# A change to a kernel

A Trainium2 kernel in Tile. Each change is traced through the code before it is run; then its result is given, and at the end why.

## The inputs

The reference program's inputs, by name, type and shape:

~~~text
x: float32 [4, 1024, 256]
ctx_768: float32 [4, 77, 192]
L0_attn_w_attn: float32 [768, 256]
L0_attn_w_proj: float32 [256, 256]
L0_xattn_Wq: float32 [256, 1024]
L0_xattn_Wk: float32 [192, 1024]
L0_xattn_Wv: float32 [192, 1024]
L0_xattn_Wo: float32 [1024, 256]
L0_xattn_bo: float32 [256]
L0_ffn_w_gate: float32 [1024, 256]
L0_ffn_w_up: float32 [1024, 256]
L0_ffn_w_down: float32 [256, 1024]
L1_attn_W: float32 [784, 256]
L1_xattn_Wq: float32 [256, 512]
L1_xattn_Wk: float32 [192, 512]
L1_xattn_Wv: float32 [192, 512]
L1_xattn_Wo: float32 [512, 256]
L1_xattn_bo: float32 [256]
L1_ffn_w_gate: float32 [704, 256]
L1_ffn_w_up: float32 [704, 256]
L1_ffn_w_down: float32 [256, 704]
~~~

## The kernel

This version passes the check below. Parts that the changes do not touch are left out, as marked.

~~~python
import math
from collections import deque
from contextlib import ExitStack
import numpy as np
import ml_dtypes
import concourse.bass as bass
import concourse.tile as tile
from concourse import mybir
from concourse._compat import with_exitstack
F32 = mybir.dt.float32
F32R = mybir.dt.float32r
BF = mybir.dt.bfloat16
I32 = mybir.dt.int32
AF = mybir.ActivationFunctionType
ALU = mybir.AluOpType
AX = mybir.AxisListType
PSUM = bass.MemoryType.PSUM
DRAM = bass.MemoryType.DRAM
B, T, C = 4, 1024, 256
NT = T // 128
H = 16
D = 16
NEG = -30000.0
ABS_ACT = (1, 5)
def const_arrays():
    bf = ml_dtypes.bfloat16
    c = {}
    c["ident"] = np.eye(128, dtype=np.float32)
    c["identb"] = np.eye(128).astype(bf)
    q = np.arange(128)[:, None]
    k = np.arange(128)[None, :]
    c["maskb"] = np.where(k > q, NEG, 0.0).astype(bf)
    c["maskTb"] = np.ascontiguousarray(c["maskb"].T)
    c["tri"] = np.where(q <= k, 1.0, 0.0).astype(np.float32)
    dl = np.zeros((2, 96, T))
    dl[:, 0:3] = 1.0
    t = np.arange(T) % 128
    for r in range(63):
        dl[0, 15 + r] = t == r + 1
        dl[1, 15 + r] = t == r + 65
    dl[0, 78] = t >= 64
    c["dl0"] = dl.astype(bf)
    dr = np.zeros((96, 4, 2, 128))
    ind = np.zeros((96, 4, 32))
    for p in range(3):
        for h in range(4):
            dr[3 + p * 4 + h, h] = -1.0
            ind[3 + p * 4 + h, h] = 1.0
    for r in range(63):
        dr[15 + r] = np.where(np.arange(128) % 64 < r + 1, NEG, 0.0)
    dr[78] = NEG
    c["dr0"] = dr.reshape(96, 1024).astype(bf)
    c["ind"] = ind.reshape(96, 128).astype(bf)
    start = 2.0 ** (-(2.0 ** (-(math.log2(H) - 3))))
    sl = np.array([start * start**i for i in range(H)], dtype=np.float32)
    parts = []
    r = sl.astype(np.float64)
    for _ in range(3):
        p = r.astype(bf)
        parts.append(p)
        r = r - p.astype(np.float64)
    pos = np.arange(T)
    hi = (pos // 8 * 8).astype(np.float64)
    lo = (pos % 8).astype(np.float64)
    rq = np.zeros((H, 12, T), np.float64)
    rk = np.zeros((H, 14, T), np.float64)
    for h in range(H):
        r = 0
        for p in parts:
            s = float(p[h])
            for w in (hi, lo):
                rq[h, r], rk[h, r] = s, w
                rq[h, r + 1], rk[h, r + 1] = w, -s
                r += 2
        rk[h, 12:] = 1.0
    c["alq"] = np.ascontiguousarray(rq.reshape(4, 4, 12, 2, 512).transpose(2, 0, 3, 1, 4)).astype(bf)
    c["alk"] = np.ascontiguousarray(rk.transpose(1, 0, 2)).astype(bf)
    return c
NF0, NP0, NS0 = 10, 8, 30
NS1 = (95, 76, 85)
class Kern:
    MAGIC = 12582912.0
    LAG0, LAG1 = 2, 2
    GQ, NQ = (2, 2, 2, 2), (12, 12, 12, 12)
    NW = ((25, 25, 38, 38),) * 4
    def const(self, *names):
        for nm, dt in names:
            t = self.cp.tile([96 if nm == "ind" else 128, 128], dt, name=nm)
            self.nc.sync.dma_start(t, self.c[nm])
            setattr(self, nm, t)
    XU = (("L0_xattn", 0), ("L0_xattn", 1), ("L1_xattn", 0))
    def __init__(self, ctx, tc, ins, out, consts, nb=B):
        self.tc, self.nc = tc, tc.nc
        nc = self.nc
        self.i, self.c, self.out = ins, consts, out
        self.nb = nb
        self.cp = ctx.enter_context(tc.tile_pool(name="cp", bufs=1))
        self.sb = ctx.enter_context(tc.tile_pool(name="sb", bufs=1))
        self.ps = ctx.enter_context(tc.tile_pool(name="ps", bufs=1, space=PSUM))
        self.dr = ctx.enter_context(tc.tile_pool(name="dr", bufs=1, space=DRAM))
        self.n = 0
        self.const(("ident", F32))
        for nm, w, v in (("mhalf", NT, -0.5), ("ones", 128, 1.0), ("eps1", 1, 1e-7), ("magic", 1, self.MAGIC)):
            t = self.cp.tile([128, w], F32, name=nm)
            nc.gpsimd.memset(t, v)
            setattr(self, nm, t)
        self.X = {}
        self.absn = 0
        self.phase, self.turn = 0, {}
        self.xs = {}
        self.ready = {}
        self.w1 = None
        self.drn = 0
    BUFS = {"X": 4, "V": 4, "QS": 2, "KS": 2, "P": 4, "ot": 2, "q4s": 2, "qr": 2, "VsJ": 4, "wst": 2, "E": 2, "kh": 1, "qp": 2, "g_ew": 2}
    BANKS = (
        {"S": (0, 1), "M": (2, 3), "M0": (0, 1, 2, 3), "Q": (2, 3), "U": (0,), "D": (0, 1), "O": (7,), "T": (4, 5, 6), "W": (4, 5, 6)},
        {"S": (0, 1), "Q": (2, 3), "U": (2, 3), "D": (2, 3), "O": (7,), "T": (4, 5, 6), "W": (4, 5, 6), "TB": (0, 1, 2, 3), "WB": (0, 1, 2, 3)},
    )
    XL = {"xX": "yTh", "R2": "yTl", "M0": "WAh", "M1": "WAl", "U0": "qp", "U1": "qp", "E": "V", "xph": "qr", "xpl": "qr"}
    FL = (
        None,
        {"xn": "ot", "xX": "QS", "E": "V", "xph": "y0", "xpl": "y1", "wst": "P", "kh": "KS", "q4s": "VsJ", "ps": 0},
        {"xn": "DL0", "xX": "QS", "E": "V", "xph": "WAh", "xpl": "WAl", "wst": "P", "kh": "yTh", "q4s": "VsJ", "ps": 1},
        {"xn": "DL1", "xX": "KS", "E": "V", "xph": "qp", "xpl": "qp", "wst": "P", "kh": "yTl", "q4s": "VsJ", "ps": 1},
    )
    @staticmethod
    def lane(alt):
        return ("TB", "WB") if (alt or {}).get("ps") else ("T", "W")
    def t(self, shape, dt, tag, alt=None):
        self.n += 1
        tag = (alt or {}).get(tag, tag)
        if tag[0] == "_":
            return self.sb.tile(shape, dt, tag=tag, name=f"s{tag}_{self.n}", bufs=2)
        return self.sb.tile(shape, dt, tag=tag, name=f"{tag}_{self.n}", bufs=self.BUFS.get(tag, 1))
    def p(self, tag):
        self.n += 1
        banks = self.BANKS[self.phase][tag]
        self.turn[banks] = self.turn.get(banks, -1) + 1
        k = banks[self.turn[banks] % len(banks)]
        return self.ps.tile([128, 512], F32, tag=f"B{k}", name=f"{tag}_{self.n}", bufs=1)
    def load_x(self, b, src):
        v = src.rearrange("(g t p) c -> g p t c", g=2, p=128)
        for g in range(2):
            self.X[b, g] = self.t([128, 4, C], F32, "X")
            self.nc.sync.dma_start(self.X[b, g], v[g])
    def store_x(self, b, dst, g, t0=0, n=4):
        v = dst.rearrange("(g t p) c -> g p t c", g=2, p=128)
        self.nc.sync.dma_start(v[g][:, t0 : t0 + n], self.X[b, g][:, t0 : t0 + n])
    def xt(self, b, i):
        return self.X[b, i // 4][:, i % 4, :]
    def split_sb(self, h, l, src, eng=None):
        nc = self.nc
        nc.scalar.activation(h, src, AF.Copy)
        (eng or nc.vector).tensor_tensor(l, src, h.bitcast(F32), ALU.subtract)
    evac_hl = split_sb
    def mm3(self, out, a, b, first=True, last=True):
        nc = self.nc
        seq = []
        for (ah, al), (bh, bl) in zip(a, b):
            seq += [(ah, bh), (ah, bl), (al, bh)]
        for n, (x, y) in enumerate(seq):
            nc.tensor.matmul(out, x, y, start=first and n == 0, stop=last and n == len(seq) - 1)
    def stats(self, x):
        nc = self.nc
        n = x.shape[1]
        st = self.t([128, 4, 6], F32, "_lnst")[:, :n]
        mv = self.t([128, 4, 2], F32, "_lnmv")[:, :n]
        for i in range(n):
            nc.vector.bn_stats(st[:, i, :], x[:, i, :])
        for i in range(n):
            nc.vector.bn_aggr(mv[:, i, :], st[:, i, :])
        rs = self.t([128, 4], F32, "_lnrs")[:, :n]
        v = self.t([128, 4], F32, "_lnv")[:, :n]
        w = self.t([128, 4], F32, "_lnw")[:, :n]
        nc.gpsimd.tensor_scalar(v, mv[:, :, 1], 1e-5, 0.0, ALU.add, ALU.add)
        nc.gpsimd.tensor_tensor(rs, v, self.mhalf[:, :n], ALU.pow)
        nc.gpsimd.tensor_tensor(w, rs, rs, ALU.mult)
        nc.gpsimd.tensor_tensor(w, w, v, ALU.mult)
        nc.gpsimd.tensor_scalar(w, w, -0.5, 1.5, ALU.mult, ALU.add)
        nc.gpsimd.tensor_tensor(rs, rs, w, ALU.mult)
        nc.gpsimd.tensor_scalar(w, mv[:, :, 0], -1.0, 1.0, ALU.mult, ALU.mult)
        return rs, w
    def ln(self, b, g, src=None, t0=0, n=4, alt=None):
        nc = self.nc
        xn = self.t([128, n if alt else 4, C], F32, "xn", alt)[:, :n]
        if src is None:
            x = self.X[b, g][:, t0 : t0 + n]
        else:
            x = xn
            nc.sync.dma_start(x, src.rearrange("(g t p) c -> g p t c", g=2, p=128)[g])
        rs, mb = self.stats(x)
        for i in range(n):
            nc.gpsimd.tensor_scalar(xn[:, i, :], x[:, i, :], mb[:, i : i + 1], rs[:, i : i + 1], ALU.add, ALU.mult)
        return xn
    def xT(self, xn, h, l, tag="T"):
        n = xn.shape[1]
        for c in range(2):
            ps = self.p(tag)
            for j in range(n):
                self.nc.tensor.transpose(ps[:, j * 128 : (j + 1) * 128], xn[:, j, c * 128 : (c + 1) * 128], self.ident)
            self.evac_hl(h[:, c, :], l[:, c, :], ps[:, : n * 128])
    def prep_w(self, src, n, name, scale_cols=None):
        nc = self.nc
        d = self.dr.tile([2, 128, 2, n], F32, name=name)
# ... lines 205 to 216 left out
    def load_w(self, d, n):
        h = self.t([128, 2, n], F32R, "WAh")
        l = self.t([128, 2, n], F32R, "WAl")
        self.nc.sync.dma_start(h.bitcast(F32), d[0])
        self.nc.sync.dma_start(l.bitcast(F32), d[1])
        return h, l
    def qkv(self, src, wd, nw, gl=None, w=None):
# ... lines 224 to 227 left out
        for c in range(2):
            self.n += 1
            dr.append(self.dr.tile([8, 128, T], BF, tag=f"dr{c}", name=f"dr{c}_{self.n}", bufs=2))
        for half in range(2):
            xn = self.ln(None, half, src, alt={"xn": "X"} if self.phase == 0 else None)
            V.append(self.t([128, 4, H * 17 + 15], F32, "V"))
            vv.append(V[half][:, :, 0 : H * 17].rearrange("p t (h e) -> p t h e", e=17))
            nc.gpsimd.memset(V[half][:, :, H * 17 :], 0.0)
            nc.gpsimd.memset(vv[half][:, :, :, 16:17], 1.0)
            h = self.t([128, 2, 512], F32R, "yTh")
            l = self.t([128, 2, 512], F32R, "yTl")
            self.xT(xn, h, l, "Q")
            yield
            hs = slice(half * 512, (half + 1) * 512)
            for c in range(2):
                pt = self.t([128, 6, 512], BF, "qp")
                for s in range(2):
                    ps = self.p("Q")
                    o = s * 256 + c * 128
                    self.mm3(ps, [(wh[:, k, o : o + 128], wl[:, k, o : o + 128]) for k in range(2)], [(h[:, k, :], l[:, k, :]) for k in range(2)])
                    r = self.t([128, 512], F32, "qr")
                    nc.scalar.activation(pt[:, 5 * s], ps, AF.Copy)
                    nc.vector.tensor_tensor(r, ps, pt[:, 5 * s], ALU.subtract)
                    nc.gpsimd.tensor_scalar(pt[:, 1 + 3 * s], r, 1.0, 1.0, ALU.mult, ALU.mult)
                    nc.gpsimd.tensor_tensor(pt[:, 2 + s], r, pt[:, 1 + 3 * s], ALU.subtract)
                    yield
                d = dr[c]
                nc.sync.dma_start(d[1:7, :, hs].rearrange("t p n -> p t n"), pt)
                nc.sync.dma_start(d[0::7, :, hs].rearrange("t p n -> p t n"), pt[:, 0::5])
            n = 256 if gl is None else 272
            for e in range(4):
                ps = self.p("Q")
                i = half * 4 + e
                tk = slice(e * 128, (e + 1) * 128)
                self.mm3(ps[:, :n], [(h[:, k, tk], l[:, k, tk]) for k in range(2)], [(wh[:, k, 512 : 512 + n], wl[:, k, 512 : 512 + n]) for k in range(2)])
                nc.scalar.activation(vv[half][:, e, :, 0:16], ps[:, :256].rearrange("p (h e) -> p h e", h=H), AF.Copy)
                if gl is not None:
                    nc.scalar.activation(gl[:, i, :], ps[:, 256:272], AF.Copy)
                yield
        return V, dr
    def stacks(self, g, dr, alibi):
        nc = self.nc
        QS = self.t([110, 2, 4, 512], BF, "QS")
        KS = self.t([110, 4, T], BF, "KS")
        c, o = g // 2, (g % 2) * 4
        for st, t0 in ((QS, (1, 0)), (KS, (4, 5))):
            for r in range(2):
                v = dr[c][t0[r] : t0[r] + 3].rearrange("t (d h) n -> (t d) h n", h=8)[:, o : o + 4, :]
                if st is KS:
                    nc.sync.dma_start(KS[r * 48 : r * 48 + 48], v)
                else:
                    for a in range(2):
                        nc.sync.dma_start(QS[r * 48 : r * 48 + 48, a], v[:, :, a * 512 : a * 512 + 512])
        if alibi:
            nc.sync.dma_start(QS[96:108], self.c["alq"][:, g])
            nc.sync.dma_start(KS[96:110], self.c["alk"][:, g * 4 : g * 4 + 4, :])
        return QS, KS
    def prep_a0(self):
        self.wa0 = self.prep_w(self.i["L0_attn_w_attn"], 768, "wa0", 256)
        self.const(("identb", BF), ("maskb", BF), ("maskTb", BF))
    def prep_p0(self):
        self.wp0 = self.prep_w(self.i["L0_attn_w_proj"], 256, "wp0")
        self.const(("tri", F32), ("ind", BF))
        yield
    def a0_max(self, st, mt, tag="M"):
        nc = self.nc
        QS, KS = st
        def unit(pieces, diag, out):
            S = self.p(tag)
            n = len(pieces)
            w = pieces[0][3] - pieces[0][2]
            st_ = 512 // n
            Sv = S.rearrange("p (n k) -> p n k", n=n)
            for x, (hh, i, k0, k1) in enumerate(pieces):
                nc.tensor.matmul(Sv[:, x, 0:w], QS[:108, i // 4, hh, i % 4 * 128 : i % 4 * 128 + 128], KS[:108, hh, k0:k1], start=x == 0, stop=not diag and x == n - 1)
            if diag:
                r = self.maskb if n == 1 else self.maskb.unsqueeze(1).to_broadcast([128, n, 128])
                o = Sv[:, 0, w - 128 : w] if n == 1 else Sv[:, :, w - 128 : w]
                nc.tensor.matmul(o, self.identb, r, start=False, stop=True)
            nc.vector.tensor_reduce(out, Sv[:, :, 0:w], AX.X, ALU.max)
        for part in range(2):
            b0 = part * 4
            yield unit([(hh, b0, part * 512, part * 512 + 128) for hh in range(4)], True, mt[:, :, b0])
            for p in range(2):
                yield unit([(p * 2 + e, b0 + 1, part * 512, part * 512 + 256) for e in range(2)], True, mt[:, p * 2 : p * 2 + 2, b0 + 1])
            for i in (2, 3):
                for hh in range(4):
                    yield unit([(hh, b0 + i, part * 512, part * 512 + (i + 1) * 128)], True, mt[:, hh, b0 + i : b0 + i + 1])
            if part == 0:
                self.a0_put_max(st, mt, 0)
        for i in range(4, 8):
            for hh in range(4):
                yield unit([(hh, i, 0, 512)], False, mt[:, hh, 4 + i : 5 + i])
        nc.vector.tensor_tensor(mt[:, :, 4:8], mt[:, :, 4:8], mt[:, :, 8:12], ALU.max)
        self.a0_put_max(st, mt, 1)
    def a0_put_max(self, st, mt, part):
        nc = self.nc
        ps = self.p("M")
        m8 = self.t([128, 4, 4], F32, "_m8")
        nc.vector.tensor_scalar(m8, mt[:, :, part * 4 : part * 4 + 4], -1.0, None, ALU.mult)
        nc.tensor.transpose(ps[:16, :128], m8.rearrange("p h i -> p (h i)"), self.ident)
        pr = self.t([16, 2, 128], BF, "VsJ")
        nc.scalar.activation(pr[:, 0, :], ps[:16, :128], AF.Copy)
        nc.vector.tensor_tensor(pr[:, 1, :], ps[:16, :128], pr[:, 0, :], ALU.subtract)
        for p in range(2):
            nc.sync.dma_start(st[0][108 + p : 109 + p, part].rearrange("o h (i n) -> o (h i) n", n=128), pr[:, p, :])
    def a0_main(self, st, V, y, g, O, pend):
        nc = self.nc
        units = [(c, j) for c in range(4) for j in range(2 * c + 2)]
        def scores(c, j):
            q0 = max(j, 2 * c) * 128
            w = (2 * c + 2) * 128 - q0
            dg = j >= 2 * c
            P = self.t([128, 4, 256], F32, "P")
            for p in range(2):
                S = self.p("S").rearrange("p (h k) -> p h k", h=2)
                for e in range(2):
                    hh = 2 * p + e
                    nc.tensor.matmul(S[:, e, 0:w], st[1][:110, hh, j * 128 : (j + 1) * 128], st[0][:110, q0 // 512, hh, q0 % 512 : q0 % 512 + w], start=e == 0, stop=not dg and e == 1)
                if dg:
                    nc.tensor.matmul(S[:, :, 0:128], self.identb, self.maskTb.unsqueeze(1).to_broadcast([128, 2, 128]), start=False, stop=True)
                nc.scalar.activation(P[:, 2 * p : 2 * p + 2, 256 - w :], S[:, :, 0:w], AF.Exp)
            return P, 256 - w
        def pv(c, j, P, o0):
            if c % 2 == 0 and j == 0:
                O[0] = self.p("O")
            o = (c % 2) * 256
            for hh in range(4):
                h = g * 4 + hh
                nc.tensor.matmul(O[0][hh * 32 : hh * 32 + 32, o + o0 : o + 256], V[j // 4][:, j % 4, h * 17 : h * 17 + 32], P[:, hh, o0:], start=c % 2 == 0 and j == 0, stop=c % 2 == 1 and j == 2 * c + 1)
            if c % 2 == 1 and j == 2 * c + 1:
                self.o_out(O[0], y, g, c // 2)
        for c, j in units:
            pend.append((pv, (c, j) + scores(c, j)))
            if len(pend) > self.LAG0:
                f, a = pend.popleft()
                f(*a)
            yield
    def o_out(self, O, y, g, ch):
        nc = self.nc
        ot = self.t([128, 512], F32, "ot")
        nc.scalar.activation(ot, O, AF.Copy)
        ps = self.p("U")[:, :512]
        for j in range(4):
            nc.tensor.transpose(ps[:, j * 128 : (j + 1) * 128], ot[:, j * 128 : (j + 1) * 128], self.ident)
        pv = ps.rearrange("p (q h e) -> p q h e", q=4, h=4)
        r = self.t([128, 4, 4], F32, "_orec")
        nc.vector.reciprocal(r, pv[:, :, :, 16])
        nc.vector.tensor_tensor(
            y[ch][:, :, g * 64 : (g + 1) * 64].rearrange("p q (h e) -> p q h e", h=4),
            pv[:, :, :, 0:16],
            r.unsqueeze(3).to_broadcast([128, 4, 4, 16]),
            ALU.mult,
        )
    def proj_res(self, b, y):
        nc = self.nc
        w = self.t([128, 2, 2, 256], F32R, "WAh")
        for t in range(2):
            nc.sync.dma_start(w[:, t].bitcast(F32), self.wp0[t])
        for jj in range(4):
            ps = self.p("Q")[:, :512]
            for c in range(2):
                for j in range(2):
                    nc.tensor.transpose(ps[:, (c * 2 + j) * 128 : (c * 2 + j + 1) * 128], y[jj // 2][:, (jj % 2) * 2 + j, c * 128 : (c + 1) * 128], self.ident)
            h = self.t([128, 2, 256], F32R, "yTh")
            l = self.t([128, 2, 256], F32R, "yTl")
            self.evac_hl(h.rearrange("p c n -> p (c n)"), l.rearrange("p c n -> p (c n)"), ps)
            po = self.p("Q")[:, :512]
            for j in range(2):
                s = slice(j * 128, (j + 1) * 128)
                self.mm3(po[:, j * 256 : (j + 1) * 256], [(h[:, k, s], l[:, k, s]) for k in range(2)], [(w[:, 0, k, :], w[:, 1, k, :]) for k in range(2)])
            xs = self.X[b, jj // 2][:, (jj % 2) * 2 : (jj % 2) * 2 + 2, :].rearrange("p t c -> p (t c)")
            nc.vector.tensor_tensor(xs, xs, po, ALU.add)
            yield
    def A0_front(self, b, w=None):
        V, dr = yield from self.qkv(self.i["x"][b], self.wa0, 768, w=w)
        st = self.stacks(0, dr, True)
        mt = self.t([128, 4, 12], F32, "_mt")
        yield from self.a0_max(st, mt, "M0" if b == 0 else "M")
        self.ready[0, b] = V, dr, st
    def A0(self, b, after):
        V, dr, st = self.ready.pop((0, b))
        y = [self.t([128, 4, C], F32, f"y{k}") for k in range(2)]
        def nxt(g, box):
            box.append(self.stacks(g, dr, True))
            mt = self.t([128, 4, 12], F32, "_mt")
            yield from self.a0_max(box[0], mt)
        O, pend = {}, deque()
        for g in range(4):
            box = []
            side = nxt(g + 1, box) if g < 3 else after
            if g == self.GQ[b]:
                side = weave(side, 28, take(after, self.NQ[b]), self.NQ[b])
            yield from weave(self.a0_main(st, V, y, g, O, pend), 20, side, self.NW[b][g])
            if g < 3:
                st = box[0]
        while pend:
            f, a = pend.popleft()
            f(*a)
        self.load_x(b, self.i["x"][b])
        yield from self.proj_res(b, y)
    def prep_ctx(self):
        nc = self.nc
        self.MD, self.UD = [], []
        for u in range(3):
            self.MD.append(self.dr.tile([128, 4, 2, 2, 4, 154], F32, name=f"MD{u}"))
            self.UD.append(self.dr.tile([616, 2, 4, 256], F32, name=f"UD{u}"))
        self.bo = []
        for L in range(2):
            t = self.cp.tile([128, 256], F32, name=f"bo{L}")
            nc.sync.dma_start(t, self.i[f"L{L}_xattn_bo"].partition_broadcast(128))
            self.bo.append(t)
    def load_ctx(self):
        nc = self.nc
        st = self.t([128, 1024], F32, "wst")[:96, : 2 * 308].rearrange("p (c n) -> p c n", c=2)
        nc.sync.dma_start(st, self.i["ctx_768"].rearrange("(c p) n -> p c n", p=96))
        self.cxh = self.t([96, 2, 308], F32R, "E")
        self.cxl = self.t([96, 2, 308], F32R, "E")
        self.split_sb(self.cxh, self.cxl, st)
    def prep_x(self, u):
        nc = self.nc
        L, half = self.XU[u]
        if u != 1:
            self.load_ctx()
        for h2 in range(4):
            o = half * 512 + h2 * 128
            hl = self.t([96, 2, 2, 2, 2, 2, 64], F32R, "xX")
            for n, nm in enumerate(("Wk", "Wv")):
                st = self.t([128, 1024], F32, "wst")[:96, :256].rearrange("p (c n) -> p c n", c=2)
                nc.sync.dma_start(st, self.i[L + "_" + nm][:, o : o + 128].rearrange("(c p) n -> p c n", p=96))
                sv = st.rearrange("p c (h d) -> p (c h) d", d=64).unsqueeze(2).to_broadcast([96, 4, 2, 64])
                self.split_sb(hl[:, n, 0].rearrange("p c h a d -> p (c h) a d"), hl[:, n, 1].rearrange("p c h a d -> p (c h) a d"), sv, nc.gpsimd)
            for n, nm in enumerate(("_Wq", "_Wo")):
                Wst = self.t([128, 2, 256], F32R, "xph" if n == 0 else "xpl")
                s2 = self.t([128, 1024], F32, "wst")[:, :512].rearrange("p (c n) -> p c n", c=2)
                sv = self.i[L + nm][o : o + 128, :].rearrange("(c p) n -> p c n", p=64)
                nc.sync.dma_start(s2[0:64], sv)
                nc.sync.dma_start(s2[64:128], sv)
                if n == 0:
                    nc.gpsimd.tensor_scalar(s2, s2, 0.125, 1.0, ALU.mult, ALU.mult)
                nc.scalar.activation(Wst, s2, AF.Copy)
                nc.gpsimd.tensor_tensor(Wst[64:128], s2[64:128], Wst[64:128].bitcast(F32), ALU.subtract)
                if n == 0:
                    ms = self.t([128, 2, 2, 4, 2, 77], F32R, "R0")
                for e in range(2):
                    hh = h2 * 2 + e
                    ps = self.p("T")
                    self.mm3(ps[:, :308], [(hl[:, n, 0, c, e].rearrange("p a d -> p (a d)"), hl[:, n, 1, c, e].rearrange("p a d -> p (a d)")) for c in range(2)], [(self.cxh[:, c, :], self.cxl[:, c, :]) for c in range(2)])
                    kk = self.t([128, 2, 308], F32R, "kh")
                    self.evac_hl(kk[:, 0], kk[:, 1], ps[:, :308])
                    if n == 0:
                        for c in range(2):
# ... lines 480 to 483 left out
                    else:
# ... lines 485 to 494 left out
                        for r0, r1 in ((0, 64), (64, 77)):
                            nc.sync.dma_start(ud[hh * 77 + r0 : hh * 77 + r1], uv[r0:r1])
                    yield
                if n == 0:
# ... lines 499 to 501 left out
    def XA(self, b, L, gs=(0, 1), alt=None, keep=None):
        nc = self.nc
        T_, W_ = self.lane(alt)
        n = len(gs) * 512
        h = self.t([128, 2, n], F32R, "xX", alt)
        l = self.t([128, 2, n], F32R, "R2", alt)
        for k, g in enumerate(gs):
            xn = self.ln(b, g, alt=alt)
            self.xT(xn, h[:, :, k * 512 : (k + 1) * 512], l[:, :, k * 512 : (k + 1) * 512], T_)
            x = self.X[b, g]
            nc.gpsimd.tensor_tensor(x, x, self.bo[L].unsqueeze(1).to_broadcast([128, 4, C]), ALU.add)
            yield
        for u in (0, 1) if L == 0 else (2,):
            if keep:
                M, U = keep
            elif alt:
                M = [self.t([128, 2, 616], F32R, f"M{c}", alt) for c in range(2)]
                U = [self.t([128, 5, 256], F32R, f"U{t}", alt) for t in range(2)]
            else:
                M = self.t([128, 2, 2, 616], F32R, "R0")
                M = [M[:, c] for c in range(2)]
                U = self.t([128, 2, 5, 256], F32R, "R1")
                U = [U[:, t] for t in range(2)]
# ... lines 525 to 531 left out
            def head(i):
                k = i - 4 * gs[0]
                tk = slice(k * 128, (k + 1) * 128)
                E = self.t([128, 616 if alt else 704], F32, "E", alt)
                mx = self.t([128, 8], F32, "_xmx")
                sm = self.t([128, 8], F32, "_xsm")
                for g in range(2):
                    S = self.p(T_)[:, :308]
                    hs = slice(g * 308, (g + 1) * 308)
                    self.mm3(S, [(h[:, c, tk], l[:, c, tk]) for c in range(2)], [(M[c][:, 0, hs], M[c][:, 1, hs]) for c in range(2)])
                    Sv = S.rearrange("p (h k) -> p h k", k=77)
                    nc.vector.tensor_reduce(mx[:, g * 4 : g * 4 + 4], Sv, AX.X, ALU.max, negate=True)
                    for k in range(4):
                        n = g * 4 + k
                        nc.scalar.activation(E[:, n * 77 : (n + 1) * 77], Sv[:, k, :], AF.Exp, bias=mx[:, n : n + 1], accum_out=sm[:, n : n + 1])
                nc.vector.reciprocal(sm, sm)
                E8 = E[:, :616].rearrange("p (h k) -> p h k", k=77)
                nc.gpsimd.tensor_tensor(E8, E8, sm.unsqueeze(2).to_broadcast([128, 8, 77]), ALU.mult)
                return E
            def tail(i, E):
# ... lines 552 to 573 left out
    def prep_f0(self):
        nc = self.nc
        self.wgud = self.dr.tile([128, 2, 4, 2, 256], BF, name="wgud")
        self.wdd = self.dr.tile([128, 2, 1024], BF, name="wdd")
        self.mean = []
        for n, nm in enumerate(("w_gate", "w_up", "w_down")):
# ... lines 580 to 582 left out
            for c in range(2):
# ... lines 584 to 587 left out
                else:
                    nc.sync.dma_start(st.rearrange("p (c n) -> p c n", c=4), src[c * 512 : (c + 1) * 512, :].rearrange("(c p) n -> p c n", p=128))
                nc.vector.tensor_reduce(acc[:, c : c + 1], st, AX.X, ALU.add, apply_absolute_value=True)
            ps = self.p("T")
            nc.tensor.matmul(ps[:, 0:2], self.ones, acc, start=True, stop=True)
            mn = self.cp.tile([128, 1], F32, name=f"mean{n}")
            nc.vector.tensor_reduce(mn, ps[:, 0:2], AX.X, ALU.add)
# ... lines 595 to 606 left out
    def F0(self, b):
# ... lines 608 to 613 left out
        for g in range(2):
            xn = self.ln(b, g)
            ac = self.t([128, 4], F32, "_f0ac")
            nc.vector.tensor_reduce(ac, xn, AX.X, ALU.max, apply_absolute_value=True)
            sc = self.t([128, 5, 4], F32, "_f0sc")
            nc.vector.tensor_scalar(ac, ac, 1e-5, None, ALU.max)
# ... lines 620 to 631 left out
            for c in range(2):
                for i in range(4):
                    nc.tensor.transpose(ps[:, (c * 4 + i) * 128 : (c * 4 + i + 1) * 128], xq[:, i, c * 128 : (c + 1) * 128], self.identb)
            nc.scalar.activation(xT, ps, AF.Copy)
            yield
            h2 = self.t([128, 2, 1024], F32, "R2")
            def up(i):
                hp = h2[:, i % 2]
                for n in range(4):
                    S = self.p("T")
# ... lines 642 to 652 left out
                a = self.t([128, 4], F32, "_f0a")
                nc.vector.tensor_reduce(a[:, 0:1], hp, AX.X, ALU.max, apply_absolute_value=True)
                nc.vector.tensor_scalar(a[:, 1:2], a[:, 0:1], sc[:, 4, i : i + 1], 1e-5, ALU.mult, ALU.max)
                nc.vector.reciprocal(a[:, 2:3], a[:, 1:2])
# ... lines 657 to 663 left out
            def down(g, i, a, hq):
                ps = self.p("W").bitcast(BF)
                for c in range(8):
                    nc.tensor.transpose(ps[:, c * 128 : (c + 1) * 128], hq[:, c * 128 : (c + 1) * 128], self.identb)
                hT = self.t([128, 1024], BF, "xpl")
                nc.scalar.activation(hT, ps, AF.Copy)
                po = self.p("W")
                for c in range(8):
                    nc.tensor.matmul(po[:, :256], hT[:, c * 128 : (c + 1) * 128], wd[:, c, :], start=c == 0, stop=c == 7)
                xr = self.X[b, g][:, i, :]
                nc.vector.scalar_tensor_tensor(xr, po[:, :256], a[:, 3:4], xr, ALU.mult, ALU.add)
# ... lines 675 to 687 left out
    def prep_a1(self):
        self.wa1 = self.prep_w(self.i["L1_attn_W"], 784, "wa1")
        yield
    def a1_gates(self, gl):
# ... lines 692 to 701 left out
        lv = lg.rearrange("p t h -> p h t")
        nc.tensor.matmul(ps[:, 0:128].rearrange("p (h t) -> p h t", h=H), self.tri, lv, start=True, stop=True)
        nc.tensor.matmul(ps[:, 128:256].rearrange("p (h t) -> p h t", h=H), self.ones, lv, start=True, stop=True)
        lt = self.t([128, 2, H, NT], F32, "g_lt")
        nc.scalar.activation(lt.rearrange("p a h t -> p (a h t)"), ps[:, 0:256], AF.Copy)
# ... lines 707 to 715 left out
        W = self.dr.tile([4, 3, 32, 128], BF, tag="locd", name=f"locd_{self.n}", bufs=2)
# ... lines 717 to 733 left out
    def eo(d):
        return sum(NT - 1 - k for k in range(d))
    def A1(self, parts):
        nc = self.nc
        DL = [self.t([96, T], BF, f"DL{s}") for s in range(2)]
        for s in range(2):
            nc.sync.dma_start(DL[s], self.c["dl0"][s])
        DU = self.t([128, 1024], F32, "DU")
        ub = DU[:, 512:1024]
        DRs = []
        def add_dr(t):
            nc.sync.dma_start(t[:96].bitcast(BF), self.c["dr0"])
            DRs.append(t[:96].bitcast(BF).rearrange("k (h j t) -> k h j t", h=4, j=2))
        add_dr(DU[:, 0:512])
        DR = {}
        Ds, O, st = {}, {}, {}
        runs = [(b, g, cs) for b, cs in parts for g in range(4)]
        chunks = [(r, b, g, c) for r, (b, g, cs) in enumerate(runs) for c in cs]
        def stack(r):
            b, g, _ = runs[r]
            st[r] = self.stacks(g, self.ready[1, b][1], False)
        def load_gates(r, b, g, c, new):
            W = self.ready[1, b][3]
            if new:
                for s in range(2):
                    nc.sync.dma_start(DL[s][3:15], W[g].rearrange("p (h j) n -> (p h) (j n)", h=4))
            for x in [c] if not new else [c] if len(DRs) == 1 else [c, c + 1]:
                DR[r, x] = DRs[self.drn % len(DRs)]
                self.drn += 1
                nc.sync.dma_start(DR[r, x][0:3].rearrange("k h j t -> k h (j t)"), W[g].rearrange("p (h j) n -> p h (j n)", h=4)[:, :, x * 256 : x * 256 + 256])
        def local(k):
            S = self.p("D")
            nc.tensor.matmul(S, self.ind, DL[0][:, k * 512 : (k + 1) * 512], start=True, stop=True)
            nc.scalar.activation(ub, S, AF.Exp)
        def decay(r, b, g, c):
            Dt = self.t([128, 2, 4, 128], F32, "y1")
            for k in range(2):
                j = 2 * c + k
                pd = self.p("D").rearrange("p (h t) -> p h t", h=4)
                for s in range(2):
                    q = slice(s * 64, s * 64 + 64)
                    nc.tensor.matmul(pd[:, :, q], DL[s][:, j * 128 : (j + 1) * 128], DR[r, c][:, :, k, q], start=s == 0, stop=s == 1)
                nc.scalar.activation(Dt[:, k], pd, AF.Exp)
            Ds[r, c] = Dt
        def scores(r, b, g, c, j):
            V, ew = self.ready[1, b][0], self.ready[1, b][2]
            hs = slice(g * 4, g * 4 + 4)
            q0 = max(j, 2 * c) * 128
            w = (2 * c + 2) * 128 - q0
            P = self.t([128, 4, 256], F32, "P")
            i0 = max(j + 1, 2 * c)
            ni = 2 * c + 2 - i0
            Vs = None
            if ni:
                Vs = self.t([128, 2, 83], F32, "VsJ")
                nc.gpsimd.memset(Vs[:, :ni, 68:83], 0.0)
                d = i0 - j - 1
                o, sd = self.eo(d) + j, NT - 1 - d
                nc.gpsimd.tensor_tensor(
                    Vs[:, :ni, 0:68].rearrange("p i (h e) -> p i h e", h=4),
                    V[j // 4][:, j % 4, g * 68 : g * 68 + 68].rearrange("p (h e) -> p h e", h=4).unsqueeze(1).to_broadcast([128, ni, 4, 17]),
                    ew[:, o : o + (ni - 1) * sd + 1 : sd, hs].unsqueeze(3).to_broadcast([128, ni, 4, 17]),
                    ALU.mult,
                )
            for p in range(2):
                S = self.p("S").rearrange("p (h k) -> p h k", h=2)
                for e in range(2):
                    hh = 2 * p + e
                    nc.tensor.matmul(S[:, e, 0:w], st[r][1][:96, hh, j * 128 : (j + 1) * 128], st[r][0][:96, q0 // 512, hh, q0 % 512 : q0 % 512 + w], start=e == 0, stop=e == 1)
                Pv = P[:, 2 * p : 2 * p + 2, 256 - w :]
                self.absn += 1
                if self.absn % 8 in ABS_ACT:
                    nc.scalar.activation(Pv, S[:, :, 0:w], AF.Abs)
                else:
                    nc.vector.tensor_reduce(Pv, S[:, :, 0:w].unsqueeze(3), AX.X, ALU.max, apply_absolute_value=True)
            Pw = P[:, :, 256 - w :]
            nc.scalar.activation(Pw, Pw, AF.Square, bias=self.eps1)
            if j >= 2 * c:
                Pd = P[:, :, 256 - w : 384 - w]
                nc.gpsimd.tensor_tensor(Pd, Pd, Ds[r, c][:, j - 2 * c], ALU.mult)
            return P, Vs, i0
        def pv(r, b, g, c, j, P, Vs, i0):
            V = self.ready[1, b][0]
            if j == 2 * c:
                O[r, c] = self.p("O")
            Oc = O[r, c]
            fin = (c > 0 and j == 2 * c - 1) or (c == 0 and j == 1)
            for i in range(max(j, 2 * c), 2 * c + 2):
                c0 = (i - 2 * c) * 128
                for hh in range(4):
                    h = g * 4 + hh
                    rows = slice(hh * 32, hh * 32 + 32)
                    if i == j:
                        lhs, o0 = V[j // 4][:, j % 4, h * 17 : h * 17 + 32], 256 + c0
                    else:
                        lhs, o0 = Vs[:, i - i0, hh * 17 : hh * 17 + 32], c0
                    nc.tensor.matmul(Oc[rows, o0 : o0 + 128], lhs, P[:, hh, c0 : c0 + 128], start=j == 2 * c and i == 2 * c, stop=fin and i == 2 * c + 1)
            if fin:
                out(b, g, c, Oc)
        def out(b, g, c, Oc):
# ... lines 834 to 845 left out
            y = self.t([128, 2, 4, 16], F32, "yy")
            nc.vector.tensor_tensor(y, pv_[:, :, :, 0:16], r.unsqueeze(3).to_broadcast([128, 2, 4, 16]), ALU.mult)
            xv = self.X[b, c // 2][:, (c % 2) * 2 : (c % 2) * 2 + 2, g * 64 : (g + 1) * 64]
            nc.gpsimd.tensor_tensor(xv, xv, y.rearrange("p q h e -> p q (h e)"), ALU.add)
        pend = deque()
        need = None
        stack(0)
        load_gates(*chunks[0], True)
        yield
        decay(*chunks[0])
        for n, (r, b, g, c) in enumerate(chunks):
            units = [2 * c, 2 * c + 1] + list(range(2 * c))
            nxt = chunks[n + 1] if n + 1 < len(chunks) else None
            new = nxt and nxt[0] != r
            if n == 0 or chunks[n - 1][1] != b:
                self.load_x(b, self.xs[b] if b in self.xs else self.i["x"][b])
            if n == 0:
                t = self.t([128, 2, 512], F32, "y0")
                for k in range(2):
                    add_dr(t[:, k])
                load_gates(*nxt, False)
            nx2 = chunks[n + 2] if n + 2 < len(chunks) else None
            if nx2 and nx2[0] == r:
                load_gates(*nx2, False)
            if c % 2 == 0:
                need = (r, c // 2)
            for m, j in enumerate(units):
                if r + 1 < len(runs) and r + 1 not in st and (1, runs[r + 1][0]) in self.ready:
                    stack(r + 1)
                pend.append((r, b, g, c, j) + scores(r, b, g, c, j))
                if len(pend) > self.LAG1:
                    pv(*pend.popleft())
                if need and (pend[0][0], pend[0][3] // 2) == need:
                    local(need[1])
                    need = None
                if nxt:
                    if new and m == 1:
                        load_gates(*nxt, True)
                    if m == (len(units) - 1 if new else min(3, len(units) - 1)):
                        decay(*nxt)
                yield
        while pend:
            pv(*pend.popleft())
            yield
    def A1_front(self, b):
        gl = self.t([128, NT, H], F32, "g_lt")
        V, dr = yield from self.qkv(self.xs[b] if b in self.xs else self.i["x"][b], self.wa1, 784, gl)
        self.ready[1, b] = (V, dr) + self.a1_gates(gl)
        yield
    def fp4(self, x, nb, guard, alt=None):
# ... lines 896 to 899 left out
        sc = self.t([128, 2, 44], F32, "q4s", alt)[:p, :, :nb]
        nc.vector.tensor_reduce(sc[:, 0], v, AX.X, ALU.max, apply_absolute_value=True)
        nc.vector.tensor_scalar(sc[:, 0], sc[:, 0], 1.0 / 6.0, guard, ALU.mult, ALU.max)
        nc.vector.tensor_scalar(sc[:, 1], sc[:, 0], -(1.0 + 2.0**-22), None, ALU.mult)
        nc.vector.reciprocal(sc[:, 1], sc[:, 1])
        nc.gpsimd.tensor_tensor(v, v, sc[:, 1].unsqueeze(2).to_broadcast([p, nb, 16]), ALU.mult)
        m = self.t([128, 704], BF, "kh", alt)[:p, :n]
        nc.scalar.activation(m, x, AF.Abs, scale=2.0**22 - 2.0**16)
        nc.vector.scalar_tensor_tensor(x, m, 1.5 * 2.0**22, x, ALU.max, ALU.add)
        nc.vector.scalar_tensor_tensor(x, m, 1.5 * 2.0**22, x, ALU.max, ALU.subtract)
        nc.gpsimd.tensor_tensor(v, v, sc[:, 0].unsqueeze(2).to_broadcast([p, nb, 16]), ALU.mult)
    KD = ((0, 128), (128, 128), (256, 128), (384, 128), (512, 96), (608, 96))
    def prep_f1_up(self):
        nc = self.nc
        self.g1d = self.dr.tile([2, 128, 2, 2, 2, 352], F32, name="g1d")
# ... lines 915 to 931 left out
    def prep_f1_down(self):
        nc = self.nc
        self.d1d = self.dr.tile([128, 2, 6, 256], F32, name="d1d")
# ... lines 935 to 949 left out
    def F1(self, b, groups=((0, 4), (4, 4)), alt=None, keep=None):
        nc = self.nc
        T_, W_ = self.lane(alt)
# ... lines 953 to 962 left out
        for t0, nt in groups:
# ... lines 964 to 972 left out
            def up(i):
                tk = slice(i * 128, (i + 1) * 128)
                hp = self.t([128, 704], F32, "E", alt)
                for q in range(2):
                    tu = self.t([128, 1024], F32, "wst", alt)
                    th, uu = tu[:, 0:352], tu[:, 512:864]
                    for n in range(2):
                        S = self.p(T_)[:, :352]
# ... lines 981 to 991 left out
            def down(g, t0, nt, i, hp):
                hh = self.t([128, 768], F32R, "xph", alt)
                hl2 = self.t([128, 768], F32R, "xpl", alt)
                pt = self.p(W_)
                for c in range(4):
                    nc.tensor.transpose(pt[:, c * 128 : (c + 1) * 128], hp[:, c * 128 : (c + 1) * 128], self.ident)
                self.evac_hl(hh[:, :512], hl2[:, :512], pt)
                po = self.p(W_)
                for c in range(2):
                    nc.tensor.transpose(po[:96, 256 + c * 128 : 384 + c * 128], hp[:, 512 + c * 96 : 608 + c * 96], self.ident)
                self.evac_hl(hh[:96, 512:], hl2[:96, 512:], po[:96, 256:])
                cs = [(slice(0, n), slice(c * 128, (c + 1) * 128)) for c, (_, n) in enumerate(self.KD)]
                self.mm3(po[:, :256], [(hh[c], hl2[c]) for c in cs], [(d1[0][cs[c][0], c, :], d1[1][cs[c][0], c, :]) for c in range(6)])
                xr = self.X[b, g][:, t0 % 4 + i, :]
                nc.vector.scalar_tensor_tensor(xr, po[:, :256], 0.5, xr, ALU.mult, ALU.add)
# ... lines 1007 to 1021 left out
def zip2(*gens):
    gens = list(gens)
    while gens:
        for g in list(gens):
            try:
                next(g)
            except StopIteration:
                gens.remove(g)
        yield
def run_all(g):
    for _ in g:
        pass
def chain(*gens):
    for g in gens:
        yield from g
def take(g, n):
    for _ in range(n):
        if next(g, g) is g:
            return
        yield
def weave(a, na, b, nb):
    live = {0: (a, na), 1: (b, nb)}
    done = [0, 0]
    while live:
        k = min(live, key=lambda k: done[k] / live[k][1])
        try:
            next(live[k][0])
            done[k] += 1
        except StopIteration:
            del live[k]
        yield
def spill(K, b):
    K.n += 1
    K.xs[b] = K.dr.tile([T, C], F32, name=f"xs{b}")
    for g in range(2):
        K.store_x(b, K.xs[b], g)
    yield
def XF(K, b):
    yield from K.XA(b, 1, (0,), K.XL)
    f1 = K.F1(b, keep=K.w1)
    yield from zip2(late(lambda: K.XA(b, 1, (1,), K.XL, K.mu)), take(f1, 20))
    yield from f1
def late(f):
    yield from f()
def schedule(K, nb):
# ... lines 1067 to 1082 left out
    for b in range(nb):
        side = chain(K.XA(nb - 1, 0), K.F0(nb - 1), spill(K, nb - 1)) if b == 0 else XF(K, b - 1)
        if b + 1 < nb:
            main = chain(take(a1, 44), weave(take(a1, 22), 22, K.A1_front(b + 1), 19), take(a1, 14))
            run_all(take(main, K.LAG1 + 1))
            run_all(weave(main, 96, side, 85 if b == 0 else 68))
        else:
            run_all(take(a1, K.LAG1 + 1))
            xf = XF(K, b - 1)
            run_all(weave(take(a1, 21), 21, take(xf, 20), 20))
            run_all(take(a1, K.LAG1 + 1))
            run_all(weave(a1, 55, zip2(xf, K.XA(b, 1, (0,), K.XL)), 62))
    b = nb - 1
    def lanes(ks):
        return zip2(*(K.F1(b, ((2 * k, 2),), K.FL[k], K.w1) for k in ks))
    run_all(weave(chain(K.XA(b, 1, (1,), {**K.XL, "ps": 1}), lanes((2, 3))), 2, lanes((0, 1)), 1))
def parts(K, phases, nb):
# ... lines 1100 to 1109 left out
    elif ph == "A1":
        K.const(("identb", BF), ("maskTb", BF), ("tri", F32), ("ind", BF))
        run_all(K.prep_a1())
        K.phase = 1
# ... lines 1114 to 1116 left out
    if ph == "F0":
        K.const(("identb", BF))
    if ph == "A0":
        run_all(K.A0_front(0))
# ... lines 1121 to 1138 left out
def decoder_kernel(ctx, tc, ins, consts, out, phases=None, nb=B):
    K = Kern(ctx, tc, ins, out, consts, nb=nb)
    if phases is None or len(phases) == 6:
        schedule(K, nb)
    else:
        parts(K, phases, nb)
_TRANS = ("L0_ffn_w_gate", "L0_ffn_w_up", "L0_ffn_w_down", "L0_attn_w_attn", "L0_xattn_Wq", "L1_xattn_Wq", "L0_attn_w_proj", "L1_attn_W")
_INS = ["x", "ctx_768", "L0_attn_w_attn", "L0_attn_w_proj", "L0_xattn_Wq", "L0_xattn_Wk", "L0_xattn_Wv", "L0_xattn_Wo", "L0_xattn_bo", "L0_ffn_w_gate", "L0_ffn_w_up", "L0_ffn_w_down", "L1_attn_W", "L1_xattn_Wq", "L1_xattn_Wk", "L1_xattn_Wv", "L1_xattn_Wo", "L1_xattn_bo", "L1_ffn_w_gate", "L1_ffn_w_up", "L1_ffn_w_down"]
# ... lines 1147 to 1159 left out
def build(nc, arrays, phases=None, nb=B):
    consts = const_arrays()
    ins = {k: nc.dram_tensor(f"in_{k}", v.shape, mybir.dt.from_np(v.dtype), kind="ExternalInput").ap() for k, v in arrays.items()}
    cs = {k: nc.dram_tensor(f"c_{k}", v.shape, mybir.dt.from_np(v.dtype), kind="ExternalInput").ap() for k, v in consts.items()}
    out = nc.dram_tensor("out", (nb, T, C), F32, kind="ExternalOutput").ap()
    with tile.TileContext(nc, schedule_with_timeline_sim=True) as tc:
        decoder_kernel(tc, ins, cs, out, phases=phases, nb=nb)
    feed = {f"in_{k}": v for k, v in arrays.items()}
    feed.update({f"c_{k}": v for k, v in consts.items()})
    return feed
def kernel(**inputs):
    import concourse.bacc as _bacc
    from concourse.bass_utils import run_bass_kernel_spmd as _run
    nc = _bacc.Bacc("TRN2", target_bir_lowering=False, num_devices=1, dynamic_dma_scratch_size=1024)
    feed = build(nc, prepare(inputs))
    r = _run(nc, [feed], core_ids=[0])
    return r.results[0]["out"]
~~~

## The check

Each version is built for the chip and then run in the instruction-level simulator with its race detector on. The run must end, and the outputs must be finite and agree with the reference within bounds. A version can fail by a data race, a semaphore race, a deadlock, NaN or inf, wrong values, a read of memory that it has not written, or a refusal by the build. The simulator fills memory that was never written with NaN and refuses most reads of bytes that still belong to an earlier tile. Tile gives a tile its slot at its first write; tiles of one tag take their slots in the order in which the code first writes them, while other ready work may be reordered; a deadlock over slots is found when the kernel is built. The race detector takes semaphore waits and drains, with what follows from them, as order. Queue order serves between TensorE's matmuls and transposes, except in the row-tile case below; on another engine it does not order a compute instruction's write after an earlier compute instruction's read, whatever the distance. It also counts as data races, when nothing orders them, two engines on one PSUM bank and 32-partition quadrant, reads included; two matmuls from different row tiles of one tiling mode into one bank and quadrant; and two Pool instructions in which different Q7 cores both read or both write the same 16 partitions, the cores being counted from each operand's start partition. A wait on an engine's compute instruction covers its earlier compute instructions. Most reads of SBUF or PSUM bytes last written under another tensor's name are refused, padding included.

## Change 1, to the kernel above

~~~diff
--- before.py
+++ after.py
@@ -343,10 +343,11 @@
                 S = self.p("S").rearrange("p (h k) -> p h k", h=2)
                 for e in range(2):
                     hh = 2 * p + e
-                    nc.tensor.matmul(S[:, e, 0:w], st[1][:110, hh, j * 128 : (j + 1) * 128], st[0][:110, q0 // 512, hh, q0 % 512 : q0 % 512 + w], start=e == 0, stop=not dg and e == 1)
-                if dg:
-                    nc.tensor.matmul(S[:, :, 0:128], self.identb, self.maskTb.unsqueeze(1).to_broadcast([128, 2, 128]), start=False, stop=True)
+                    nc.tensor.matmul(S[:, e, 0:w], st[1][:110, hh, j * 128 : (j + 1) * 128], st[0][:110, q0 // 512, hh, q0 % 512 : q0 % 512 + w], start=e == 0, stop=e == 1)
                 nc.scalar.activation(P[:, 2 * p : 2 * p + 2, 256 - w :], S[:, :, 0:w], AF.Exp)
+            if dg:
+                Pd = P[:, :, 256 - w : 384 - w]
+                nc.gpsimd.affine_select(Pd, Pd, [[0, 4], [1, 128]], ALU.is_ge, 0.0, base=0, channel_multiplier=-1)
             return P, 256 - w
         def pv(c, j, P, o0):
             if c % 2 == 0 and j == 0:
~~~

### Trace

1. The diff has one hunk, in `scores` inside `a0_main`.
   - The score matmul's flag becomes `stop=e == 1`.
   - The mask matmul from `identb` and `maskTb` into `S[:, :, 0:128]` is deleted. It touched PSUM tags B0 and B1.
   - After both `Exp` calls, a GpSimd `affine_select` runs in place on `P[:, :, 256 - w : 384 - w]`. That is SBUF tag "P", 4 buffers, F32.
   - No new tile, tag, semaphore or DMA appears.

2. Is the PSUM group still well formed? For p=0, e=0 has start=True and e=1 has start=False, stop=True. The e=0 matmul clears the bits of the whole bank, and e=1 writes disjoint columns at 256, where it overwrites clear bits. The Trainium skill's PSUM page describes this idiom and says that `last_mm` has no observable effect. `Exp` then reads `S[:, :, 0:w]`, all of it written by the two matmuls. The deleted matmul carried no explicit wait, and Exp's dependency moves to the remaining matmuls.

3. Does the select address the right columns and keep the right side? P holds keys on partitions and queries along the free dimension.
   - Unit (0,0): q0=0, w=256, so Pd is P[:,:,0:128], queries 0..127 against keys 0..127. Columns 128..255 are later queries and need no mask.
   - Unit (0,1): q0=128, w=128, so Pd is P[:,:,128:256], the diagonal block.
   - Unit (1,0): j=0 < 2, so dg is false and nothing is selected.
   - Last unit (3,7): q0=896, w=128, so Pd is P[:,:,128:256].

   The pattern `[[0, 4], [1, 128]]` with `channel_multiplier=-1` gives q − k, and `is_ge` keeps q ≥ k. This matches the causal mask, with shape 128×4×128 on both sides.

4. Is the operand legal and ordered? Pool touches SBUF only and P is F32, so the no-PSUM rule holds. In and out both start at partition 0, so each Q7 core stays on its own 16 partitions; neighbouring Pool work from `stats` also uses partition 0. The two Exps write P, the select rewrites it, and `pv` reads it through `P[:, hh, o0:]`. All name the same tile, whose dependencies Tile tracks, and the call is issued before `return P`, hence before `pv` is issued.

5. What now reaches `Exp` in the masked half? Previously −30000 was added there before Exp, so the value was 0. Now the raw score minus the row maximum enters. The subtracted maximum comes from `a0_max`, whose diagonal pieces still add `self.maskb`, so it covers only k ≤ q. It does not bound keys with k > q.

6. How large can the raw value be? In `const_arrays`, `rq, rk = s, w` then `w, -s` give slope·(k − q), positive above the diagonal. With H=16, log2(16) − 3 = 1, so start = 2^(−0.5) = 0.7071, the slope of head 0. Head 1 has 0.5, at most 63.5, far from trouble. Within one diagonal block k − q reaches 127: 0.7071·127 = 89.80; 126 gives 89.10; 125 gives 88.39. Natural log of the largest fp32 is 88.72.

7. Does the content score bring it below 88.72? At unit (0,0) of g=0, key 127 and query 0, Exp sees 89.80 + s(0,127) − s(0,0), since query 0 has only key 0 in its maximum. Overflow follows unless the difference is below about −1.08. At 126 the margin is 0.37. There are 8 diagonal blocks per batch and 4 batches, so 32 places at distance 127 and 64 at 126. For ordinary score spreads at least one exceeds the limit; a wider spread helps as many as it hurts. The input scale is not visible in the printed lines, and `prep_w` and `prepare` are partly left out.

8. Does the select hide the inf? It runs after Exp has stored to P, so the inf exists in SBUF between the two instructions. The fill of 0.0 replaces it before `pv`, if the select does not multiply; the final outputs may then be finite and right. The Trainium skill does not describe this select's arithmetic. Its ScalarE page gives the function +Inf→+Inf. An inf that `Exp` produces on the way is still a failure of this check.

9. Weighing: addressing, ordering, PSUM flags and legality all close. The remaining fault is Exp overflow on head 0's unmasked upper triangle, met in the first A0 diagonal units. It is nearly certain numerically; the doubt is whether a transient inf that is later overwritten is caught. The forecast is inf on the way, with a pass as the alternative.

Verdict before the run: it produces NaN or inf (chance of passing: 27 in 100).

### Result

The version produced NaN or inf.

~~~text
NonfiniteError: dt.float32@S_150_734_set:[[512, 128], [1, 512]]_acted has 17 nonfinite elements, 0.02593994140625%
~~~

## Trying a fix

Steps 5 to 7 found this. The message counts 17 nonfinite elements in `S_150_734`, 0.0259 percent of 128 by 512, the activation's full `w=256` footprint. The repair must bound the diagonal scores before `Exp`, without changing any allowed score.

~~~diff
--- before.py
+++ after.py
@@ -345,4 +345,6 @@
                     hh = 2 * p + e
                     nc.tensor.matmul(S[:, e, 0:w], st[1][:110, hh, j * 128 : (j + 1) * 128], st[0][:110, q0 // 512, hh, q0 % 512 : q0 % 512 + w], start=e == 0, stop=e == 1)
+                if dg:
+                    nc.vector.tensor_scalar(S[:, :, 0:128], S[:, :, 0:128], 80.0, None, ALU.min)
                 nc.scalar.activation(P[:, 2 * p : 2 * p + 2, 256 - w :], S[:, :, 0:w], AF.Exp)
             if dg:
~~~

Allowed scores sit at or near zero after the maximum is subtracted, so the clamp at 80 leaves them alone. Masked ones reach at most exp(80), about 5.5e34, finite in fp32, and `affine_select` zeroes them before `pv`. VectorE rewrites fp32 words of PSUM in place; Tile orders it between the matmuls and `Exp` on the same bank. No slot is added. The remaining risks are a second fault in the select or altered scheduling, both small. Chance of passing: 88 in 100.

The patched version passed the check.

The pass confirms that bounding the diagonal scores cures the overflow in the simulator (the patched version was not run on a chip), and that the select's side and fill are right. The select on GpSimd stays; `Exp` on diagonal units now also waits for VectorE. The forecast's "Allowed scores sit at or near zero" is false: they are at most about zero and may lie far below, where the clamp leaves them alone too.

## Why change 1 failed

The rule comes from the code's arithmetic and the check: every value that `Exp` produces must be finite, also one that a later instruction overwrites. A maximum protects only the entries that it covers. Before the change, the `identb` and `maskTb` matmul added −30000 ahead of `Exp`, so the uncovered entries became 0.

On a chip the outcome is unclear: the select might overwrite the inf with 0.0 (not run).

The trace in hindsight. The forecast was right. Steps 5 and 6 decided it, and their arithmetic holds on a recount, as do step 7's margins of 1.08 and 0.37 and its 32 and 64 places over 8 blocks and 4 batches. Step 7 rested on a guess about score spread, since the input scale is not printed; the first run settles that doubt. Its sentence that a wider spread helps as many as it hurts is false: a wider spread also lifts places at shorter distances over the limit. The reported unit holds only three places of head 0 at distances 126 and 127, so at least 14 of its 17 nonfinite elements lie closer to the diagonal. The run also settles step 9's doubt: an inf that would be overwritten later is reported at the activation.

The patched version bears out step 3: with finite scores, the select's columns and direction give outputs that agree with the reference. What the select makes of an inf stays open, since the failing run ended at the activation and the patched version feeds it none.

To carry over. When a mask is moved from before an exponential to after it, check whether the subtracted maximum also covers the masked entries, and compare the largest unmasked argument, position bias included, with 88.72 for fp32.
